# A change to a kernel

A Trainium2 kernel in raw Bass. Each change is traced through the code before it is run; then its result is given, and at the end why.

## The inputs

From the reference program:

~~~python
kernel_name = 'mk_conv_seq_d2_conv_nchw32_r4_f5168c'
~~~

The reference program's inputs, by name, type and shape:

~~~text
x: float32 [16, 32, 32, 32]
L0_conv_w1: float32 [32, 32, 3, 3]
L0_conv_b1: float32 [32]
L0_conv_w2: float32 [32, 64, 3, 3]
L0_conv_b2: float32 [32]
L0_conv_w3: float32 [32, 96, 3, 3]
L0_conv_b3: float32 [32]
L0_conv_w4: float32 [32, 128, 3, 3]
L0_conv_b4: float32 [32]
L0_conv_w5: float32 [32, 160, 3, 3]
L0_conv_b5: float32 [32]
L0_conv_w6: float32 [32, 160, 3, 3]
L0_conv_b6: float32 [32]
L0_conv_H: float32 [32, 32]
L1_conv_w1: float32 [192, 32, 1, 1]
L1_conv_w2: float32 [192, 1, 3, 3]
L1_conv_w3: float32 [32, 192, 1, 1]
~~~

## The kernel

This version passes the check below. Parts that the changes do not touch are left out, as marked.

~~~python
import numpy as np
import concourse.bass as bass
from concourse import mybir
from contextlib import ExitStack
F32 = mybir.dt.float32
F32R = mybir.dt.float32r
F16 = mybir.dt.float16
BF16 = mybir.dt.bfloat16
ALU = mybir.AluOpType
ACT = mybir.ActivationFunctionType
AX = mybir.AxisListType
B, C, S = 16, 32, 32
PX = S * S
NP = 128
PAIRS = B // 2
BATCH = 4
NB = B // BATCH
PLANES = 192
NG = PLANES // C
# ... lines 20 to 22 left out
MAGIC = 12582912.0
IN_BF16 = MAGIC + 0x4340
ZERO = 192.0
HALF = 512
GRANT = 4
MADE = 12
ROWS = 8
RUN = 2 * S
# ... lines 31 to 35 left out
PH = S // 2
FS = PH + 1
FIELD = FS * FS
CUT = 386
SLOT = 3 * CUT
# ... lines 41 to 45 left out
MIX = 9 * C
# ... lines 47 to 50 left out
def by_rows(pixels):
    return pixels.rearrange("p (a l b) -> p a b l", l=S, b=2)
# ... lines 53 to 58 left out
def dense_block(nc, block, semaphore, x_res, x_pads, x_mix, w_conv, bias, w_mix, h_cols, h_rows, b6, w_int, ident_in, keep):
    with ExitStack() as ctx:
        def sb(name, shape, dt=F32):
            return ctx.enter_context(nc.sbuf_tensor(name, shape, dt))
        sem = semaphore
# ... lines 64 to 69 left out
        hc = sb("hc", [NP, 3, S])
        hr = sb("hr", [96, S])
        bias_sb = sb("bias_sb", [NP, 4])
        b6_sb = sb("b6_sb", [NP, 1])
        ident, ones = keep.ident, keep.ones
        w2_sum = sb("w2_sum", [NP, NG])
        stat, top, top_d, inv = sb("stat", [NP, 3]), sb("top", [3, 1]), sb("top_d", [3, 3]), sb("inv", [NP, 3])
        x_own = [[sb(f"x_own{p}{u}", [NP, ROWS, RUN]) for u in range(2)] for p in range(2)]
        D = [[sb(f"D{f}{u}", [NP, 2, ROWS, RUN], F32R) for u in range(2)] for f in range(4)]
        r = [sb(f"r{u}", [64, 8, 2, S]) for u in range(2)]
        part = [sb(f"part{u}", [64, 8, 2, S]) for u in range(2)]
        F = [sb(f"F{u}", [NP, 2, HALF]) for u in range(2)]
        F_hl = [sb(f"F_hl{u}", [NP, 2, 2, HALF], F32R) for u in range(2)]
        X4 = [sb(f"X4{u}", [96, 2, HALF], F32R) for u in range(2)]
        Y = sb("Y", [NP, 2, 8, MIX])
        mix_raw = Y[:, 0, 0:2]
        Zt = sb("Zt", [96, 2, PX])
        St = sb("St", [NP, 2, PX // 4])
        xb = [sb(f"xb{p}", [NP, 2, PX // 4]) for p in range(2)]
        sums_ps = ctx.enter_context(nc.psum_tensor("sums_ps", [NP, 4, HALF], F32))
        mix_ps = ctx.enter_context(nc.psum_tensor("mix_ps", [NP, 4, HALF], F32))
# ... lines 91 to 110 left out
        s1_begun, s1_done, zt_done = sem("s1_begun"), sem("s1_done"), sem("zt_done")
        s3_done, st_done, sum_done = sem("s3_done"), sem("st_done"), sem("sum_done")
        xb_in = [sem(f"xb_in{p}") for p in range(2)]
        mx_done = keep.mx_done
        int_in, id_in, stat_ready, stat_turned = sem("int_in"), sem("id_in"), sem("stat_ready"), sem("stat_turned")
# ... lines 116 to 128 left out
        def conv_sums(s, u):
            return (mix_ps if is_first(s) else sums_ps)[:, 2 * u:2 * u + 2]
        def own_sum(s, u, f):
            return conv_sums(s, u)[64:NP, (f - 1) // 2, :]
        def side_sums(s, u, f):
            if f == 4:
                return conv_sums(s, u)[:, 0, :]
            return sums_ps[:, 2 * u + 1, :] if is_first(s) else mix_ps[:, u, :]
        def banks(p, u):
            return sums_ps if not u and is_before_last(p) else mix_ps
# ... lines 139 to 144 left out
        def is_last(s):
            return isinstance(s, int) and s == PAIRS
        def is_before_last(s):
            return isinstance(s, int) and s == PAIRS - 1
        def mixed(p, u):
            at = 0 if is_before_last(p) else PX // 4 * u
            return banks(p, u)[0:96, :, at:at + PX // 4] if is_before_last(p) else mix_ps[0:96, :, at:at + PX // 4]
        def no_next(s):
            return isinstance(s, int) and s >= PAIRS - 1
        @block.sync
        def _(sp):
# ... lines 156 to 187 left out
            sp.dma_start(hr[:], h_rows).then_inc(h_in, 16)
            sp.dma_start(mix_raw.rearrange("p k m -> p (k m)"), w_mix).then_inc(mix_in, 16)
            sp.dma_start(b6_sb[:], b6).then_inc(c_in, 16)
            sp.dma_start(ident[:], ident_in).then_inc(id_in, 16)
            def step(s, odd, batch):
# ... lines 193 to 225 left out
                sp.wait_ge(mx_done, p + GRANT)
# ... lines 227 to 229 left out
        def _(pool):
# ... lines 231 to 234 left out
            nc.gpsimd.memset(keep.c2_most[:], 0.0).then_inc(keep.made, 1)
            pool.wait_ge(w_quantised, 1)
            w_q = keep.w_q
            for g in range(NG):
                pool.wait_ge(own_ready[1], (2 + g // 3) * 3 + 1)
                values = w_q[:, W3:WX].rearrange("p (g t) -> p g t", t=16)[:, g, :]
                nc.gpsimd.tensor_tensor(
                    out=keep.diag[:, g], in0=keep.blocks[:].unsqueeze(1).broadcast_to([NP, 16, C]),
                    in1=values.unsqueeze(2).broadcast_to([NP, 16, C]), op=ALU.mult).then_inc(keep.made, 1)
            w3 = w_q[:, W1:W3].rearrange("p (g m) -> p g m", m=NP)
            pool.wait_ge(own_ready[1], 4 * 3 + 1)
            for half in (0, 64):
                nc.gpsimd.tensor_copy(keep.w3_swap[:, :, half:half + 64], w3[:, :, 64 - half:NP - half])\
                    .then_inc(keep.made, 1)
        @block.scalar
        def _(act):
# ... lines 251 to 289 left out
            def high_4(s, u):
# ... lines 291 to 293 left out
                for h in range(2):
                    k = slice(32 * h, 32 * h + 32)
                    last = nc.scalar.activation(X4[u][k, h], part[u][k].rearrange("p a b l -> p (a b l)"), ACT.Relu)
                last.then_inc(x4_hi[u], 1)
            def copy_4(u):
                for h in range(2):
                    k = slice(32 * h, 32 * h + 32)
                    last = nc.scalar.activation(X4[u][64:96, h], part[u][k].rearrange("p a b l -> p (a b l)"),
                                                ACT.Relu)
                last.then_inc(x4_copied[u], 1)
            def take_mix(p, u, groups=range(8)):
                n = p * 2 + u
                act.wait_ge(s1_done, p + GRANT)
                for g in groups:
                    act.wait_ge(y_done, n * 8 + g + 1)
                    nc.scalar.activation(Y[:, u, g], banks(p, u)[:, g % 4, 0:MIX], ACT.Copy).then_inc(y_out, 1)
# ... lines 310 to 331 left out
            def step(s, odd, batch):
# ... lines 333 to 369 left out
                if not is_before_last(s):
                    copy_4(1)
            steps(act, step)
            act.wait_ge(sum_done, 2 * PAIRS - 2)
            for q in range(4):
                nc.scalar.activation(fields_phase(keep, NB - 1, 0, q), values_phase(keep, NB - 1, 0, q), ACT.Copy)
            act.wait_ge(sum_done, 2 * PAIRS)
            for q in range(4):
                last = nc.scalar.activation(fields_phase(keep, NB - 1, 2, q), values_phase(keep, NB - 1, 2, q),
                                            ACT.Copy)
            last.then_inc(keep.last_fields, 1)
        @block.vector
        def _(dve):
            for free in (zt_done, st_done, mx_done):
                dve.sem_inc(free, GRANT)
# ... lines 385 to 392 left out
            def split_2(s, u):
                dve.wait_ge(high2_done[u], s + 1)
                for b in range(2):
                    last = nc.vector.scalar_tensor_tensor(
                        out=own(2, u, 1)[:, :, b, :], in0=part[u][:, :, b, :], scalar=0.0,
                        in1=own(2, u, 0)[:, :, b, :].bitcast(F32), op0=ALU.max, op1=ALU.subtract)
                last.then_inc(own_ready[u], 1)
# ... lines 400 to 421 left out
            def low_4(s, u):
                dve.wait_ge(x4_hi[u], s + 1)
                for h in range(2):
                    k, low = slice(32 * h, 32 * h + 32), slice(32 - 32 * h, 64 - 32 * h)
                    last = nc.vector.scalar_tensor_tensor(
                        out=X4[u][low, h], in0=part[u][k].rearrange("p a b l -> p (a b l)"), scalar=0.0,
                        in1=X4[u][k, h].bitcast(F32), op0=ALU.max, op1=ALU.subtract)
                last.then_inc(x4_lo[u], 1)
            def turn_s1(p, u):
                n = p * 2 + u
                dve.wait_ge(s1_done, p + (1 + GRANT + (u if is_before_last(p) else 0)))
                dve.wait_ge(s3_done, n + (GRANT - 1))
# ... lines 434 to 439 stand in the diff
                    St[:, u].rearrange("p (l i) -> p l i", i=C),
                    banks(p, u)[:, 2 + u, 0:PX // 4].rearrange("p (o l) -> p l o", o=C)).then_inc(st_done, 1)
            def add_up(p, u, odd, batch):
                m, pair = 2 * (1 - odd) + u, 1 - odd
                if u == 0:
                    dve.wait_ge(c_in, 32)
                    dve.wait_ge(xb_in[pair], (batch + 1) * 16)
                dve.wait_ge(st_done, p * 2 + u + (1 + GRANT))
                st = St[:, u].rearrange("p (l pi i) -> p pi l i", l=PH // 2, pi=2)
                xt = xb[pair][:, u].rearrange("p (l pi i) -> p pi l i", l=PH // 2, pi=2)
                for pi in range(2):
                    for a in range(2):
                        k = slice(64 * a, 64 * a + 64)
                        last = nc.vector.scalar_tensor_tensor(
                            out=keep.values[64 * pi:64 * pi + 64, batch, m, PH // 2 * a:PH // 2 * (a + 1), :],
                            in0=st[k, pi], scalar=b6_sb[k], in1=xt[k, pi], op0=ALU.add, op1=ALU.add)
                last.then_inc(sum_done, 1)
            def largest(p, odd, batch):
                dve.wait_ge(sum_done, p * 2 + 2)
                m = 2 * (1 - odd)
                nc.vector.tensor_reduce(keep.mx[:, bass.ts(p, 1)], keep.values[:, batch, m:m + 2],
                                        AX.XYZ, ALU.max, apply_absolute_value=True).then_inc(mx_done, 1)
            def largest_last(u):
                dve.wait_ge(sum_done, 2 * PAIRS - 1 + u)
                nc.vector.tensor_reduce(keep.mx[:, PAIRS - 1 + u:PAIRS + u], keep.values[:, NB - 1, 2 + u],
                                        AX.XY, ALU.max, apply_absolute_value=True).then_inc(mx_done, 1)
# ... lines 466 to 470 left out
            def link(ins):
                done[0] += 1
                ins.then_inc(chain, 1)
                dve.wait_ge(chain, done[0])
            def weight_peaks():
                w = w_raw[:].rearrange("p n m -> p (n m)")
                dve.wait_ge(int_in, 16)
                nc.vector.tensor_reduce(stat[:, 0:1], w[:, 0:W1], AX.X, ALU.max, apply_absolute_value=True)
                nc.vector.tensor_reduce(stat[:, 1:2], w[:, WX:W2], AX.X, ALU.max, apply_absolute_value=True)
                nc.vector.tensor_reduce(stat[:, 2:3], w[:, W1:W3], AX.X, ALU.max, apply_absolute_value=True)\
                    .then_inc(stat_ready, 1)
            def top_weights():
                dve.wait_ge(stat_turned, 1)
                dve.wait_ge(id_in, 16)
                link(nc.vector.tensor_reduce(top[:], sums_ps[0:3, 1, 0:NP], AX.X, ALU.max))
                nc.vector.tensor_scalar(top_d[:], ident[0:3, 0:3], top[:], None, ALU.mult).then_inc(top_ready, 1)
            def weight_scales():
                dve.wait_ge(spread, 1)
                link(nc.vector.tensor_scalar(keep.w_scale[:], sums_ps[:, 3, HALF - 3:HALF], 1.0 / QMAX, SMALL,
# ... lines 490 to 492 left out
            def quantise_weights():
                w = w_raw[:].rearrange("p n m -> p (n m)")
                for n, (a, b) in enumerate(((0, W1), (W3, W2), (W1, W3))):
                    last = nc.vector.tensor_scalar(w[:, a:b], w[:, a:b], inv[:, n:n + 1], MAGIC,
                                                   ALU.mult, ALU.add)
                link(last)
                link(nc.vector.tensor_scalar(keep.w_q[:], w[:, 0:W2], MAGIC, None, ALU.subtract))
            def sum_weights():
                w_q = keep.w_q
                link(nc.vector.tensor_reduce(w2_sum[:], w_q[:, WX:W2].rearrange("p (g t) -> p g t", t=9),
                                             AX.X, ALU.add))
                nc.vector.tensor_scalar(keep.w2_bias[:], w2_sum[:], -ZERO, None, ALU.mult)
                with nc.allow_low_precision("sums of at most 42, exact in bfloat16"):
                    nc.vector.tensor_reduce(keep.w3_sum[:], w_q[:, W1:W3].rearrange("p (g m) -> p m g", m=NP),
                                            AX.X, ALU.add)
                for q in range(4):
                    last = nc.vector.tensor_copy(keep.blocks[32 * q:32 * q + 32],
                                                 ident[32 * q:32 * q + 32, 32 * q:32 * q + 32])
                last.then_inc(w_quantised, 1)
# ... lines 512 to 516 left out
            def low_w(n):
                dve.wait_ge(w_hi, n + 1)
                cols = slice(64 if n in ALONE else 0, NP)
# ... lines 520 to 538 left out
            def step(s, odd, batch):
                p = s - 1
                before = 1 - odd, batch - odd
                if is_last(s):
                    turn_s1(p - 1, 1)
                    turn_back(p - 1, 0)
                    turn_back(p - 1, 1)
                    add_up(p - 1, 0, *before)
                    turn_s1(p, 0)
                    add_up(p - 1, 1, *before)
# ... lines 549 to 556 stand in the diff
                    return
                if is_first(s):
                    dve.wait_ge(zeroed, 2)
                if not is_second(s):
                    split(s, 1, 0)
                    if has_finish(s):
                        turn_s1(p - 1, 1)
                    split(s, 1, 1)
# ... lines 565 to 615 left out
                else:
                    turn_s1(p, 0)
# ... lines 618 to 620 left out
        def _(pe):
            pe.sem_inc(s3_done, GRANT)
            pe.sem_inc(s1_done, GRANT)
            def conv(s, u, f, n, bank, start):
                for d in TAPS:
                    for h, (wp, xp) in enumerate(((0, 0), (0, 1), (1, 0))):
                        last = nc.tensor.matmul(tap_out(conv_sums(s, u)[:, bank, :], d), w_hl[:, wp, n, d, :],
                                                tap_in(D[f][u][:, xp], d), start=start and d == 1 and h == 0,
                                                stop=d == 2 and h == 2, skip_group_check=True)
                return last
# ... lines 631 to 633 left out
            def turn_peaks():
                pe.wait_ge(id_in, 16)
                pe.wait_ge(stat_ready, 1)
                pe.wait_ge(added[0], 1)
                nc.tensor.transpose(sums_ps[0:3, 1, 0:NP], stat[:], ident[:]).then_inc(stat_turned, 1)
            def spread_weights():
                pe.wait_ge(top_ready, 1)
                pe.wait_ge(added[1], 1)
                nc.tensor.matmul(sums_ps[:, 3, HALF - 3:HALF], ones[0:3, :], top_d[:], start=True, stop=True)\
# ... lines 643 to 652 left out
            def conv0_first(u):
                for n, (w, x) in enumerate(((0, 0), (1, 0), (0, 1))):
# ... lines 655 to 661 left out
                    for d in TAPS:
                        last = nc.tensor.matmul(tap_out(conv_sums(0, u)[:, 0, :], d), w_hl[:, w, 0, d, :],
                                                tap_in(D[0][u][:, x], d), start=n == 0 and d == 1,
                                                stop=n == 2 and d == 2, skip_group_check=True)
                last.then_inc(conv0_done[u], 1)
# ... lines 667 to 669 left out
            def conv_alone(s, u, f, n):
                weights(s, n + 1)
                for d in TAPS:
                    for w, x in ((0, 1), (1, 0)):
                        last = nc.tensor.matmul(tap_out(side_sums(s, u, f), d), w_hl[:, w, n, d, :],
                                                tap_in(D[f - 1][u][:, x], d), start=d == 1 and w == 0,
                                                stop=d == 2 and w == 1, skip_group_check=True)
                last.then_inc(conv_done[u], 1)
# ... lines 678 to 692 left out
            def mix_ready(p, u):
                pe.wait_ge(f_lo[u], p + 1)
                if banks(p, u) is not sums_ps:
                    for done in (zt_done, st_done) if u else (zt_done,):
                        pe.wait_ge(done, p * 2 + GRANT)
# ... lines 698 to 700 left out
            def mix_rows(p, u, g):
                h, k = g // 4, slice(NP * (g % 4), NP * (g % 4) + NP)
                if g >= 4:
                    pe.wait_ge(y_out, (p * 2 + u) * 8 + (g - 3))
                elif banks(p, u) is sums_ps and g % 2 == 0:
                    pe.wait_ge(added[g // 2], 2 * PAIRS)
                y = banks(p, u)[:, g % 4, 0:MIX]
                for n, (wp, xp) in enumerate(((0, 0), (0, 1), (1, 0))):
                    nc.tensor.matmul(y, F_hl[u][:, xp, h, k], mix_hl[:, wp],
                                     start=n == 0, stop=False, skip_group_check=True)
            def mix_x4(p, u, g):
                nc.tensor.matmul(banks(p, u)[:, g % 4, 0:MIX], X4[u][:, g // 4, NP * (g % 4):NP * (g % 4) + NP],
                                 mix4_hl[:], start=False, stop=True, skip_group_check=True).then_inc(y_done, 1)
# ... lines 714 to 723 left out
            def stage1(p, *us):
                pe.wait_ge(y_out, p * 16 + 8 * (us[-1] + 1))
                pe.sem_inc(s1_begun, 1)
                out = banks(p, us[0])
                for d in range(3):
                    for j in range(4):
                        k = slice(32 * j, 32 * j + 32)
                        for dy in range(3):
                            at = 96 * d + 32 * dy
                            y = Y[k, us[0]:us[-1] + 1, :, at:at + 32].rearrange("k u g o -> k (u g) o")
                            last = nc.tensor.matmul(out[32 * dy:32 * dy + 32, j, 0:PX // 4 * len(us)], hc[k, d], y,
                                                    start=d == 0, stop=d == 2, skip_group_check=True)
                last.then_inc(s1_done, 1)
            def stage3(p, u):
                pe.wait_ge(zt_done, p * 2 + (u + 1 + GRANT))
                zt = Zt[:, u, :].rearrange("p (o q l) -> p q o l", q=4, o=C)
                for q in range(4):
# ... lines 741 to 746 stand in the diff
                                     skip_group_check=True)
            def step(s, odd, batch):
                p = s - 1
                dct = not is_first(s)
                if is_last(s):
                    mix_ready(p, 0)
                    for g in range(4):
# ... lines 754 to 760 left out
                    pe.wait_ge(zt_done, p * 2 + GRANT)
                    for u in range(2):
                        stage3(p - 1, u)
                    stage1(p, 0)
                    mix_ready(p, 1)
                    mix_x4_ready(p, 1)
                    for g in range(4):
                        mix_rows(p, 1, g)
                        mix_x4(p, 1, g)
                    stage3(p, 0)
                    for g in range(4, 8):
                        mix_rows(p, 1, g)
                        mix_x4(p, 1, g)
# ... lines 774 to 781 stand in the diff
                    pe.wait_ge(sum_done, p * 2 + 2)
                    idle(1)
                    return
                if is_first(s):
                    conv0_first(0)
                    conv0_first(1)
                    conv0_on(0, 0)
                    conv0_on(0, 1)
# ... lines 790 to 809 left out
                if has_finish(s):
                    pe.wait_ge(y_out, p * 16 + 8)
                    stage3(p - 1, 0)
                    stage3(p - 1, 1)
# ... lines 814 to 827 left out
            for _ in range(8):
                nc.tensor.matmul(mix_ps[:, 3, 0:NP], ones[:], ones[:], start=True, stop=True)
            steps(pe, step)
def quantised_block(nc, block, semaphore, out, keep):
    w_q, fields, ident, ones = keep.w_q, keep.fields, keep.ident, keep.ones
    minus_zero, zero_pt, c2_most, w3_swap, diag = (
        keep.minus_zero, keep.zero_pt, keep.c2_most, keep.w3_swap, keep.diag)
    with ExitStack() as ctx:
        def sb(name, shape, dt=F32):
            return ctx.enter_context(nc.sbuf_tensor("q_" + name, shape, dt))
        def sem(name):
            return semaphore("q_" + name)
        stat = sb("stat", [NP, 3])
        top = sb("top", [1, 3])
        sc = sb("sc", [NP, 3, 5])
        last_scale = sb("last_scale", [NP, 1])
        w1_bias = sb("w1_bias", [NP, NG])
        xq = sb("xq", [NP, NB, SLOT])
        x_low = xq[:].bitcast(BF16).rearrange("p b (n k) -> p (b n) k", k=2)[:, :, 0]
        I = sb("I", [NP, NG, NB, SLOT], F16)
        by_tile = I[:].rearrange("p g b (k n) -> p (g b k n)", n=CUT).rearrange("p (t n) -> p t n", n=2 * CUT)
# ... lines 849 to 857 stand in the diff
        turned_ps, spread_ps = ps[:, 6], ps[:, 7]
        chain = sem("chain")
        stat_ready, turned, top_ready, spread = sem("stat_ready"), sem("turned"), sem("top_ready"), sem("spread")
        scale_ready, scaled, inverse = sem("scale_ready"), sem("scaled"), sem("inverse")
        xq_ready, xq_act = sem("xq_ready"), sem("xq_act")
        w1_summed, w1_bias_ready = sem("w1_summed"), sem("w1_bias_ready")
        c1_folded, c2_folded = sem("c1_folded"), sem("c2_folded")
        c2_last, c2_last_dve, c2_relu = sem("c2_last"), sem("c2_last_dve"), sem("c2_relu")
        c2_half = sem("c2_half")
        c1_done, c1_out, c1_out_dve = sem("c1_done"), sem("c1_out"), sem("c1_out_dve")
# ... lines 868 to 874 left out
        def _(sp):
            for b in range(NB):
                for n, (h, cols) in enumerate(c3_pieces(b)):
                    sp.wait_ge(c3_out, 2 * b + n + 1)
                    at = slice(HALF * h + cols.start, HALF * h + cols.stop)
# ... lines 880 to 884 left out
        def _(act):
            act.sem_inc(c2_out, GRANT)
# ... lines 887 to 900 left out
            with act.Fori(0, NG - 1) as g:
                for b in range(NB):
                    act.wait_ge(c2_done, g * NB + (b + 1))
                    nc.scalar.activation(I[:, g, b, 0:PX], ps[:, 2 * b:2 * b + 2].rearrange("p k n -> p (k n)"),
                                         ACT.Relu, bias=keep.w2_bias[:, bass.ts(g, 1)]).then_inc(c2_out, 1)
            for b in (0, 2):
                act.wait_ge(c2_done, (NG - 1) * NB + (b + 1))
                for h in range(2):
                    at = slice(HALF * h, HALF * h + HALF)
                    nc.scalar.activation(I[:, NG - 1, b, at], ps[:, 2 * b + h], ACT.Relu,
                                         bias=keep.w2_bias[:, NG - 1:NG]).then_inc(c2_last, 1)
                act.wait_ge(c2_last_dve, b // 2 + 1)
                nc.scalar.activation(I[:, NG - 1, b + 1, 0:PX], I[:, NG - 1, b + 1, 0:PX], ACT.Relu).then_inc(c2_relu, 1)
            act.wait_ge(c2_relu, 2)
            act.wait_ge(scale_ready, 3)
            for b in range(NB):
                mine = slice(5 if b == 0 else 4, NG)
                nc.scalar.activation(Iq[:, mine, b, 0:PX], I[:, mine, b, 0:PX], ACT.Identity, bias=zero_pt[:],
                                     scale=sc[:, 2, 3:4]).then_inc(q3_act, 1)
        @block.vector
        def _(dve):
            dve.sem_inc(c2_folded, GRANT)
            done = [0]
            def link(ins):
                done[0] += 1
                ins.then_inc(chain, 1)
                dve.wait_ge(chain, done[0])
            def rescale(n, between=None):
                v = sc[:, n]
                if n:
                    dve.wait_ge(scaled, n)
# ... lines 932 to 938 stand in the diff
                dve.wait_ge(spread, n + 1)
                if n:
                    link(nc.vector.tensor_scalar(v[:, 1:2], spread_ps[:, 0:1], v[:, 0:1], SMALL * QMAX,
                                                 ALU.mult, ALU.max))
                    nc.vector.reciprocal(v[:, 4:5], v[:, 1:2]).then_inc(inverse, 1)
                    nc.vector.tensor_scalar(v[:, 2:3], v[:, 1:2], 1.0 / QMAX, None, ALU.mult).then_inc(scaled, 1)
                    dve.wait_ge(inverse, n)
                    nc.vector.scalar_tensor_tensor(out=v[:, 3:4], in0=v[:, 4:5], scalar=QMAX, in1=v[:, 0:1],
                                                   op0=ALU.mult, op1=ALU.mult).then_inc(scale_ready, 1)
                else:
                    nc.vector.tensor_scalar(v[:, 2:3], spread_ps[:, 0:1], 1.0 / QMAX, SMALL,
                                            ALU.mult, ALU.max).then_inc(scaled, 1)
                    dve.wait_ge(scaled, 1)
                    nc.vector.reciprocal(v[:, 3:4], v[:, 2:3]).then_inc(scale_ready, 1)
                dve.wait_ge(scale_ready, n + 1)
            def keep_w1_bias():
# ... lines 955 to 962 stand in the diff
                                        ALU.mult, ALU.add).then_inc(xq_ready, 1)
            def fold_pair(i):
                dve.wait_ge(c1_out, 2 * i + 2)
                if i == 1:
                    nc.vector.tensor_tensor(out=c1_most[:], in0=c1_pair(by_tile, 0), in1=c1_pair(by_tile, 1),
                                            op=ALU.max).then_inc(c1_folded, 1)
                else:
                    dve.wait_ge(c1_folded, i - 1)
                    nc.vector.tensor_tensor(out=c1_most[:], in0=c1_most[:], in1=c1_pair(by_tile, i),
                                            op=ALU.max).then_inc(c1_folded, 1)
            since = 1
            for m, n in enumerate(C1_DVE):
                until = sum(pair[1] < n - 2 for pair in C1_PAIRS)
                for i in range(since, until):
                    fold_pair(i)
# ... lines 978 to 984 stand in the diff
                dve.wait_ge(c1_out, len(C1_ACT) - 1 + n)
                dve.wait_ge(c1_folded, len(C1_PAIRS) - 1)
                nc.vector.tensor_tensor(out=c1_most[:, n], in0=c1_most[:, n],
                                        in1=by_tile[:, C1_ACT[n - 2]], op=ALU.max).then_inc(c1_folded, 1)
# ... lines 989 to 998 stand in the diff
                for at, ready in ((slice(0, two), q2_first), (slice(two, SLOT), q2_ready)):
                    for b in range(2):
                        nc.vector.tensor_scalar(q2[:, 0, b, at], I[:, 0, b, at], sc[:, 1, 3:4], ZERO,
                                                ALU.mult, ALU.add).then_inc(ready, 1)
            def quantise(g, par, batches=range(NB)):
                for b in batches:
                    nc.vector.tensor_scalar(q2[:, par, b], I[:, g, b, :], sc[:, 1, 3:4], ZERO,
                                            ALU.mult, ALU.add).then_inc(q2_ready, 1)
            def peaks(g):
                for b in range(NB):
                    dve.wait_ge(c2_out, g * NB + (b + 1 + GRANT))
                    dve.wait_ge(c2_folded, g * NB + (b - 1 + GRANT))
                    most = c2_most[:, b % 2]
                    nc.vector.tensor_tensor(out=most, in0=most, in1=I[:, g, b, 0:PX],
                                            op=ALU.max).then_inc(c2_folded, 1)
            def last_peaks(g):
                for b in range(NB):
                    dve.wait_ge(c2_out, g * NB + (b + 1 + GRANT))
                    dve.wait_ge(c2_folded, g * NB + ((b - 1 if b < 2 else b) + GRANT))
                    most = c2_most[:, b % 2 if b < 2 else 0]
                    nc.vector.tensor_tensor(out=most, in0=most, in1=I[:, g, b, 0:PX],
                                            op=ALU.max).then_inc(c2_folded, 1)
                    if b == 1:
                        dve.wait_ge(c2_folded, g * NB + (2 + GRANT))
                        link(nc.vector.tensor_tensor(out=c2_most[:, 0], in0=c2_most[:, 0], in1=c2_most[:, 1],
                                                     op=ALU.max))
            def take_last(b):
# ... lines 1026 to 1032 stand in the diff
                link(nc.vector.tensor_tensor(out=c2_most[:, 0], in0=c2_most[:, 0], in1=I[:, NG - 1, 0, 0:PX],
                                             op=ALU.max))
                link(nc.vector.tensor_tensor(out=c2_most[:, 1, 0:HALF], in0=c2_most[:, 0, 0:HALF],
                                             in1=c2_most[:, 0, HALF:PX], op=ALU.max))
            def fold_third():
                most = c2_most[:, 1, 0:HALF]
                for h in range(2):
# ... lines 1040 to 1048 stand in the diff
            with dve.Fori(0, NG // 2 - 1) as k:
                for par in range(2):
                    peaks(k * 2 + par)
                    quantise(k * 2 + (par + 2), par)
            last_peaks(NG - 2)
            take_last(1)
            fold_first()
# ... lines 1056 to 1062 stand in the diff
                    if b >= 2:
                        dve.wait_ge(stored[b % 2][h], 16)
                    dve.wait_ge(c3_done, 2 * b + n + 1)
                    at = slice(HALF * h + cols.start, HALF * h + cols.stop)
                    nc.vector.scalar_tensor_tensor(
                        out=res[:, b % 2, at], in0=c3_home(ps, b, n), scalar=last_scale[:],
                        in1=keep.values[:, b].rearrange("p m l i -> p (m l i)")[:, at],
                        op0=ALU.mult, op1=ALU.add).then_inc(c3_out, 1)
            for b in range(NB):
                for mine in (slice(0, 2), slice(2, 5)) if b == 0 else (slice(0, 4),):
                    nc.vector.tensor_scalar(Iq[:, mine, b, 0:PX], I[:, mine, b, 0:PX], sc[:, 2, 3:4], ZERO,
                                            ALU.mult, ALU.add).then_inc(q3_ready, 1)
                if b == 0:
                    dve.wait_ge(scaled, 3)
                    nc.vector.tensor_tensor(out=last_scale[:], in0=sc[:, 2, 2:3], in1=keep.w_scale[:, 2:3],
                                            op=ALU.mult).then_inc(scale_read, 1)
                    dve.wait_ge(scale_read, 1)
                if b:
                    add_result(b - 1)
            add_result(NB - 1)
# ... lines 1083 to 1090 stand in the diff
                nc.tensor.matmul(spread_ps[:, 0:1], ones[0:1, :], top[0:1, n:n + 1],
                                 start=True, stop=True).then_inc(spread, 1)
            def keep_busy(count, bank=5):
                for _ in range(count):
                    nc.tensor.matmul(ps[:, bank], w_q[:, 0:NP], w_q[:, 0:HALF], start=True, stop=True)
            def sum_w1():
                for g in range(NG):
                    last = nc.tensor.matmul(ps[:, 5, g:g + 1], w_q[:, NP * g:NP * g + NP], minus_zero[:, 0:1],
                                            start=True, stop=True)
                last.then_inc(w1_summed, 1)
# ... lines 1101 to 1103 left out
            def offset(n):
                for h in range(2):
                    nc.tensor.matmul(c1_slot(ps, n)[:, h], w_q[:, NP * (n // 6):NP * (n // 6) + NP],
                                     minus_zero[:, 0:CUT], start=True, stop=False, skip_group_check=True)
            for n in C1_AHEAD:
                offset(n)
            for n in range(C1_TILES):
                if n >= 4:
                    mine, out_by = (C1_DVE, c1_out_dve) if n - 4 in C1_DVE else (C1_ACT, c1_out)
# ... lines 1113 to 1119 left out
                for h in range(2):
                    at = CUT * (2 * (n % 6) + h)
                    last = nc.tensor.matmul(c1_slot(ps, n)[:, h], w_q[:, NP * (n // 6):NP * (n // 6) + NP],
                                            x_low[:, at:at + CUT], start=n not in C1_OFFSET, stop=True,
                                            skip_group_check=True)
                last.then_inc(c1_done, 1)
            pe.wait_ge(c1_out_dve, len(C1_DVE))
            for last in range(2, -1, -1):
                pe.wait_ge(c1_out, len(C1_ACT) - last)
# ... lines 1129 to 1135 stand in the diff
            pe.wait_ge(inverse, 1)
            keep_busy(1)
            pe.wait_ge(scale_ready, 2)
            keep_busy(2)
            def c2_pair(g, two):
                par, sets = g % 2, (g * NB + two) // 2
                if g or two:
# ... lines 1143 to 1145 left out
                if g:
                    pe.wait_ge(c2_out, (g - 1) * NB + two + 2 + GRANT)
                for n, quarter in enumerate(zip(*(c2_tile(row, col) for row in range(2) for col in range(2)))):
# ... lines 1149 to 1152 left out
                    for row, col, b, h, pi, u, v, first, final in quarter:
                        rows = slice(64 * row, 64 * row + 64)
# ... lines 1155 to 1157 left out
                        last = nc.tensor.matmul(
# ... lines 1159 to 1161 left out
                            stop=final and row != b, skip_group_check=True)
                        if final and row == b:
                            last.then_inc(c2_half, 1)
                last.then_inc(c2_done, 2)
# ... lines 1166 to 1168 left out
            def zero_points(*banks):
                for bank in banks:
                    nc.tensor.matmul(ps[:, bank], keep.w3_sum[:], minus_zero[:], start=True, stop=False,
                                     skip_group_check=True)
            pe.wait_ge(c2_last, 2)
            pe.wait_ge(c2_last_dve, 1)
# ... lines 1175 to 1180 left out
            pe.wait_ge(c2_last_dve, 2)
            keep_busy(2, 4)
            pe.wait_ge(chain, C2_LINKS)
# ... lines 1184 to 1190 left out
            for b in range(NB):
# ... lines 1192 to 1194 left out
                for n, (h, cols) in enumerate(c3_pieces(b)):
                    bank = c3_home(ps, b, n)
                    if n == 2:
                        pe.wait_ge(c3_out, 1)
                        nc.tensor.matmul(bank, keep.w3_sum[:], minus_zero[:, cols], start=True, stop=False,
                                         skip_group_check=True)
                    for g in range(NG):
# ... lines 1202 to 1206 left out
                        last = nc.tensor.matmul(bank, w3,
                                                Iq[:, g, b, HALF * h + cols.start:HALF * h + cols.stop], start=False,
                                                stop=g == NG - 1, skip_group_check=True)
                    last.then_inc(c3_done, 1)
def c2_tile(row, col):
    for b, h in ((0, 0), (0, 1), (1, 0), (1, 1)) if row == 0 else ((1, 0), (1, 1), (0, 0), (0, 1)):
        pi = col ^ b
        taps = [(u, v) for u in range(2) for v in ((row,) if row == pi else (0, 1))]
        for n, (u, v) in enumerate(taps):
# ... lines 1216 to 1222 stand in the diff
C1_PAIRS = list(zip(C1_ACT[0:-2:2], C1_ACT[1:-2:2]))
C1_OFFSET = C1_DVE + [0, 1, 2, 5, 8, 10, 13, 15, 18, 21, 23, 26, 28, 31, 33, 35]
C1_AHEAD = [0, 1, 2]
def c3_pieces(b):
    whole = slice(0, HALF)
    return [(0, whole), (1, whole)] if b < NB - 1 else [(0, whole), (1, slice(0, HALF // 2)), (1, slice(HALF // 2, HALF))]
def c3_home(ps, b, n):
    return ps[:, 0, 0:HALF // 2] if n == 2 else ps[:, 2 * b + n, c3_pieces(b)[n][1]]
def c1_slot(ps, n):
    return ps[:, 2 * (n % 4):2 * (n % 4) + 2, 0:CUT]
# ... lines 1233 to 1236 left out
    return by_tile[:, a:b + 1:b - a]
class Kept:
    pass
def program(nc, x_res, x_pads, x_mix, w_conv, bias, w_mix, h_cols, h_rows, b6, w_int, ident, out):
    keep = Kept()
    with ExitStack() as ctx:
        def sb(name, shape, dt=F32):
# ... lines 1244 to 1250 stand in the diff
        keep.minus_zero, keep.zero_pt = sb("minus_zero", [NP, HALF], BF16), sb("zero_pt", [NP, 1])
        keep.c2_most = sb("c2_most", [NP, 2, PX], F16)
        keep.w3_swap = sb("w3_swap", [NP, NG, NP], BF16)
        keep.diag = sb("diag", [NP, NG, 16, C], BF16)
        keep.w2_bias = sb("w2_bias", [NP, NG])
        keep.w3_sum = sb("w3_sum", [NP, NP], BF16)
        keep.w_scale = sb("w_scale", [NP, 3])
        keep.w_q = sb("w_q", [NP, W2], BF16)
# ... lines 1259 to 1264 stand in the diff
def lay_out(a):
    f = {n: np.asarray(v) for n, v in a.items()}
    groups = ((0, (1, 2)), (0, (3, 4)), (1, (0, 2)), (1, (3, 4)), (2, (3, 4)), (3, (0, 4)))
    w_conv = np.zeros((4, C, len(groups), 3, 2, 2, C), np.float32)
    for n, (feature, convs) in enumerate(groups):
        for h, conv in enumerate(convs):
            if conv:
                w = f[f"L0_conv_w{conv}"][:, C * feature:C * feature + C]
# ... lines 1273 to 1276 left out
    x_pads = np.zeros((B, 4, C, ROWS, 2, S), np.float32)
    for q, u in enumerate((0, 2, -2, 4)):
        for a, b in np.ndindex(8, 2):
            if 0 <= 4 * a + b + u < S:
# ... lines 1281 to 1283 left out
    w6 = f["L0_conv_w6"].transpose(1, 3, 2, 0).reshape(5, C, MIX)
# ... lines 1285 to 1287 left out
    x_mix = f["x"].reshape(B, C, 8, 2, 2, S).transpose(0, 1, 3, 2, 4, 5)
    H = f["L0_conv_H"]
    order = np.arange(S).reshape(2, PH // 2, 2).transpose(0, 2, 1).reshape(S)
    h_cols = np.zeros((4, S, 3, S), np.float32)
    h_rows = np.zeros((3, S, S), np.float32)
    for d in range(3):
        lo, hi = max(0, 1 - d), min(S, S + 1 - d)
        h_rows[d, :, lo:hi] = H.T[:, lo + d - 1:hi + d - 1]
    h_cols[:] = h_rows.transpose(1, 0, 2)[:, :, order]
    j = np.arange(S).reshape(8, 2, 2).transpose(1, 0, 2).reshape(S)
    h_rows = h_rows[:, j].reshape(3, S, PH, 2).transpose(0, 1, 3, 2)
    b6 = np.tile(f["L0_conv_b6"], 4)[:, None]
    w1 = np.zeros((BATCH, C, NG, BATCH, C), np.float32)
    w3 = np.zeros((BATCH, C, NG, BATCH, C), np.float32)
    for m in range(BATCH):
        w1[m, :, :, m, :] = f["L1_conv_w1"].reshape(NG, C, C).transpose(2, 0, 1)
        w3[m, :, :, m, :] = f["L1_conv_w3"].reshape(C, NG, C).transpose(2, 1, 0)
    w2 = np.tile(f["L1_conv_w2"].reshape(NG, C, 9).transpose(1, 0, 2).reshape(C, NG * 9), (4, 1))
    w_x = np.zeros((2, 2, C, NG, 2, 2, 2, 2), np.float32)
    taps = f["L1_conv_w2"].reshape(NG, C, 3, 3)
# ... lines 1308 to 1312 left out
    x_res = f["x"].reshape(PAIRS, 2, C, PH, 2, 2, PH // 2, 2).transpose(0, 5, 7, 2, 1, 6, 4, 3)
    w_int = np.concatenate([w1.reshape(NP, -1), w3.reshape(NP, -1), w_x.reshape(NP, -1), w2], 1)
    return {
        "x_res": x_res.reshape(PAIRS, NP, 2 * PX // 4), "x_pads": x_pads.reshape(B, NP, DSZ), "w_conv": w_conv.reshape(NP, 6, 3 * NP), "bias": bias,
        "x_mix": x_mix.reshape(B, C, PX), "w_mix": w_mix.reshape(NP, 2 * MIX), "h_cols": h_cols.reshape(NP, 3 * S), "h_rows": h_rows.reshape(96, S),
        "b6": b6, "w_int": w_int,
        "ident": np.eye(NP, dtype=np.float32),
    }
def kernel(**inputs):
# ... lines 1322 to 1331 left out
    got = np.asarray(r.results[0]["out_0"]).reshape(NB, 2, 2, C, BATCH, PH, PH)
    return np.ascontiguousarray(got.transpose(0, 4, 3, 6, 1, 5, 2)).reshape(B, C, S, S)
~~~

## The check

Each version is built for the chip and then run in the instruction-level simulator with its race detector on. The run must end, and the outputs must be finite and agree with the reference within bounds. A version can fail by a data race, a semaphore race, a deadlock, NaN or inf, wrong values, a read of memory that it has not written, or a refusal by the build. The simulator fills memory that was never written with NaN and refuses most reads of bytes that still belong to an earlier tile.

## Change 1, to the kernel above

~~~diff
--- before.py
+++ after.py
@@ -434,6 +434,14 @@
                 nc.vector.transpose(
                     Zt[:, u, :].rearrange("p (o l) -> p o l", l=S),
                     mixed(p, u).rearrange("p j (g o) -> p o g j", o=C)).then_inc(zt_done, 1)
+            def turn_s1_last():
+                dve.wait_ge(s1_done, PAIRS - 1 + (2 + GRANT))
+                dve.wait_ge(s3_done, 2 * PAIRS - 1 + (GRANT - 1))
+                for half in range(2):
+                    o = slice(C // 2 * half, C // 2 * (half + 1))
+                    nc.vector.transpose(
+                        Zt[:, 1, :].rearrange("p (o l) -> p o l", l=S)[:, o],
+                        mixed(PAIRS - 1, 1).rearrange("p j (g o) -> p o g j", o=C)[:, o]).then_inc(zt_done, 1)
             def turn_back(p, u):
                 dve.wait_ge(s3_done, p * 2 + u + (1 + GRANT))
                 nc.vector.transpose(
@@ -549,8 +557,10 @@
                     turn_back(p, 0)
                     add_up(p, 0, odd, batch)
                     largest(p - 1, *before)
-                    turn_s1(p, 1)
+                    turn_s1_last()
                     largest_last(0)
+                    dve.wait_ge(mx_done, GRANT + PAIRS)
+                    nc.vector.tensor_reduce(keep.most[:], keep.mx[:, 0:PAIRS], AX.X, ALU.max).then_inc(keep.most_ready, 1)
                     turn_back(p, 1)
                     add_up(p, 1, odd, batch)
                     largest_last(1)
@@ -741,6 +751,16 @@
                     last = nc.tensor.matmul(banks(p, u)[32 * q:32 * q + 32, 2 + u, 0:PX // 4], hr[:], zt[:, q],
                                             start=True, stop=True, skip_group_check=True)
                 last.then_inc(s3_done, 1)
+            def stage3_last():
+                zt = Zt[:, 1, :].rearrange("p (o q l) -> p q o l", q=4, o=C)
+                for half in range(2):
+                    pe.wait_ge(zt_done, 2 * PAIRS + (half + GRANT))
+                    for q in range(4):
+                        last = nc.tensor.matmul(
+                            banks(PAIRS - 1, 1)[32 * q:32 * q + 32, 3, NP * half:NP * half + NP], hr[:],
+                            zt[:, q, C // 2 * half:C // 2 * (half + 1)], start=True, stop=True,
+                            skip_group_check=True)
+                last.then_inc(s3_done, 1)
             def idle(count):
                 for _ in range(count):
                     nc.tensor.matmul(sums_ps[:, 0], keep.w_q[:, 0:NP], keep.minus_zero[:], start=True, stop=True,
@@ -774,8 +794,8 @@
                     stage1(p, 1)
                     pe.wait_ge(keep.made, MADE)
                     pe.wait_ge(st_done, p * 2 + (1 + GRANT))
-                    idle(5)
-                    stage3(p, 1)
+                    idle(2)
+                    stage3_last()
                     idle(2)
                     pe.wait_ge(st_done, p * 2 + (2 + GRANT))
                     idle(5)
@@ -849,9 +869,9 @@
         x_cuts = xq[:].rearrange("p b (k n) -> p (b k) n", n=CUT)
         f_cuts = fields[:].rearrange("p b (k n) -> p (b k) n", n=CUT)
         Iq = I[:].bitcast(BF16)
-        c1_peak = sb("c1_peak", [NP, len(C1_DVE) + 1])
+        c1_tree = sb("c1_tree", [NP, TREE + len(C1_DVE)], F16)
         c1_most = sb("c1_most", [NP, 2, 2 * CUT], F16)
-        c2_peak = sb("c2_peak", [NP, 3])
+        c2_tree = sb("c2_tree", [NP, HALF // 2 + 2], F16)
         q2 = sb("q2", [NP, 2, NB, SLOT], BF16)
         res = sb("res", [NP, 2, BATCH * PH * PH])
         ps = ctx.enter_context(nc.psum_tensor("ps", [NP, 8, HALF], F32))
@@ -932,7 +952,7 @@
                     link(nc.vector.tensor_tensor(out=v[:, 0:1], in0=sc[:, n - 1, 2:3],
                                                  in1=keep.w_scale[:, n - 1:n], op=ALU.mult))
                 dve.wait_ge(turned, n + 1)
-                nc.vector.tensor_reduce(top[0:1, n:n + 1], turned_ps[0:1, 0:NP], AX.X, ALU.max)\
+                nc.vector.tensor_reduce(top[0:1, n:n + 1], turned_ps[0:1, 0:NP if n else 2 * NP], AX.X, ALU.max)\
                     .then_inc(top_ready, 1)
                 if between:
                     between()
@@ -955,8 +975,6 @@
                 dve.wait_ge(w1_summed, 1)
                 nc.vector.tensor_copy(w1_bias[:], ps[:, 5, 0:NG]).then_inc(w1_bias_ready, 1)
             dve.wait_ge(keep.made, MADE)
-            dve.wait_ge(keep.mx_done, GRANT + PAIRS + 1)
-            nc.vector.tensor_reduce(stat[:, 0:1], keep.mx[:], AX.X, ALU.max).then_inc(stat_ready, 1)
             rescale(0, between=keep_w1_bias)
             for cuts in (slice(0, 2), slice(2, 6), slice(6, 9)):
                 nc.vector.tensor_scalar(x_cuts[:, cuts], f_cuts[:, cuts], sc[:, 0, 3:4], IN_BF16,
@@ -978,7 +996,7 @@
                 since = max(since, until)
                 dve.wait_ge(c1_done, n + 1)
                 nc.vector.tensor_scalar(c1_tile(by_tile, n), c1_slot(ps, n), 0.0, 0.0, ALU.max, ALU.max,
-                                        accum_out=c1_peak[:, m:m + 1]).then_inc(c1_out_dve, 1)
+                                        accum_out=c1_tree[:, TREE + m:TREE + m + 1]).then_inc(c1_out_dve, 1)
             for i in range(since, len(C1_PAIRS)):
                 fold_pair(i)
             for n in range(2):
@@ -989,10 +1007,9 @@
             dve.wait_ge(c1_out_dve, len(C1_DVE))
             dve.wait_ge(c1_folded, len(C1_PAIRS) + 1)
             link(nc.vector.tensor_tensor(out=c1_most[:, 0], in0=c1_most[:, 0], in1=c1_most[:, 1], op=ALU.max))
-            link(nc.vector.tensor_tensor(out=c1_most[:, 1, 0:CUT], in0=c1_most[:, 0, 0:CUT],
+            link(nc.vector.tensor_tensor(out=c1_tree[:, 0:TREE], in0=c1_most[:, 0, 0:CUT],
                                          in1=c1_most[:, 0, CUT:2 * CUT], op=ALU.max))
-            link(nc.vector.tensor_reduce(c1_peak[:, len(C1_DVE):], c1_most[:, 1, 0:CUT], AX.X, ALU.max))
-            nc.vector.tensor_reduce(stat[:, 1:2], c1_peak[:], AX.X, ALU.max).then_inc(stat_ready, 1)
+            nc.vector.tensor_reduce(stat[:, 1:2], c1_tree[:], AX.X, ALU.max).then_inc(stat_ready, 1)
             rescale(1)
             def quantise_halves():
                 two = 2 * FIELD
@@ -1026,7 +1043,7 @@
                 dve.wait_ge(c2_done, (NG - 1) * NB + (b + 1))
                 nc.vector.tensor_scalar(I[:, NG - 1, b, 0:PX], ps[:, 2 * b:2 * b + 2].rearrange("p k n -> p (k n)"),
                                         keep.w2_bias[:, NG - 1:NG], 0.0, ALU.add, ALU.max,
-                                        accum_out=c2_peak[:, b // 2:b // 2 + 1]).then_inc(c2_last_dve, 1)
+                                        accum_out=c2_tree[:, (HALF + b) // 2:(HALF + b) // 2 + 1]).then_inc(c2_last_dve, 1)
             def fold_first():
                 dve.wait_ge(c2_last, 2)
                 dve.wait_ge(c2_folded, (NG - 1) * NB + GRANT)
@@ -1040,9 +1057,8 @@
                     dve.wait_ge(c2_last, 3 + h)
                     link(nc.vector.tensor_tensor(out=most, in0=most,
                                                  in1=I[:, NG - 1, 2, HALF * h:HALF * h + HALF], op=ALU.max))
-                link(nc.vector.tensor_tensor(out=c2_most[:, 0, 0:HALF // 2], in0=most[:, 0:HALF // 2],
+                link(nc.vector.tensor_tensor(out=c2_tree[:, 0:HALF // 2], in0=most[:, 0:HALF // 2],
                                              in1=most[:, HALF // 2:HALF], op=ALU.max))
-                link(nc.vector.tensor_reduce(c2_peak[:, 2:3], c2_most[:, 0, 0:HALF // 2], AX.X, ALU.max))
             quantise_halves()
             quantise(0, 0, range(2, NB))
             quantise(1, 1)
@@ -1056,7 +1072,7 @@
             take_last(3)
             fold_third()
             dve.wait_ge(c2_last_dve, 2)
-            nc.vector.tensor_reduce(stat[:, 2:3], c2_peak[:], AX.X, ALU.max).then_inc(stat_ready, 1)
+            nc.vector.tensor_reduce(stat[:, 2:3], c2_tree[:], AX.X, ALU.max).then_inc(stat_ready, 1)
             rescale(2)
             def add_result(b):
                 for n, (h, cols) in enumerate(c3_pieces(b)):
@@ -1083,8 +1099,15 @@
         @block.tensor
         def _(pe):
             def spread_stat(n, between=None):
-                pe.wait_ge(stat_ready, n + 1)
-                nc.tensor.transpose(turned_ps[0:1, 0:NP], stat[:, n:n + 1], ident[:]).then_inc(turned, 1)
+                if n:
+                    pe.wait_ge(stat_ready, n)
+                    nc.tensor.transpose(turned_ps[0:1, 0:NP], stat[:, n:n + 1], ident[:]).then_inc(turned, 1)
+                else:
+                    pe.wait_ge(keep.most_ready, 1)
+                    nc.tensor.transpose(turned_ps[0:1, 0:NP], keep.most[:], ident[:])
+                    pe.wait_ge(keep.mx_done, GRANT + PAIRS + 1)
+                    nc.tensor.transpose(turned_ps[0:1, NP:2 * NP], keep.mx[:, PAIRS:PAIRS + 1], ident[:])\
+                        .then_inc(turned, 1)
                 if between:
                     between()
                 pe.wait_ge(top_ready, n + 1)
@@ -1129,7 +1152,7 @@
                 keep_busy(2, 1)
             pe.wait_ge(c1_folded, len(C1_PAIRS) + 1)
             keep_busy(2)
-            for links in range(LINKS + 1, LINKS + 4):
+            for links in range(LINKS + 1, LINKS + 3):
                 pe.wait_ge(chain, links)
                 keep_busy(1)
             spread_stat(1, between=lambda: keep_busy(2))
@@ -1216,7 +1239,8 @@
             yield row, col, b, h, pi, u, v, n == 0, n == len(taps) - 1
 C2_TURNS = {4: 2, 8: 6, 10: 8}
 LINKS = 0
-C2_LINKS = LINKS + 10
+C2_LINKS = LINKS + 8
+TREE = CUT
 C1_TILES = 6 * NG
 C1_DVE = [3, 7, 11, 16, 20, 25, 29, 32]
 C1_ACT = [n for n in range(C1_TILES) if n not in C1_DVE]
@@ -1244,7 +1268,7 @@
             return ctx.enter_context(nc.sbuf_tensor(name, shape, dt))
         keep.fields = sb("fields", [NP, NB, SLOT])
         keep.values = sb("values", [NP, NB, BATCH, PH, PH])
-        keep.mx = sb("mx", [NP, PAIRS + 1])
+        keep.mx, keep.most = sb("mx", [NP, PAIRS + 1]), sb("most", [NP, 1])
         keep.ident, keep.ones = sb("ident", [NP, NP]), sb("ones", [NP, NP])
         keep.magic = sb("magic", [NP, 1])
         keep.blocks = sb("blocks", [NP, C], BF16)
@@ -1259,6 +1283,7 @@
         def semaphore(name):
             return ctx.enter_context(nc.semaphore(name))
         keep.made, keep.last_fields, keep.mx_done = semaphore("made"), semaphore("last_fields"), semaphore("mx_done")
+        keep.most_ready = semaphore("most_ready")
         block = ctx.enter_context(nc.Block())
         dense_block(nc, block, semaphore, x_res, x_pads, x_mix, w_conv, bias, w_mix, h_cols, h_rows, b6, w_int, ident, keep)
         quantised_block(nc, block, semaphore, out, keep)
~~~

### Trace

**Step 1, inventory.**
- `turn_s1_last` (vector): two half transposes from `mixed(15, 1)` into `Zt[:, 1]`, each incrementing `zt_done`.
- Last vector step: calls it, then reduces `mx[:, 0:16]` into `keep.most` and increments `most_ready`.
- `stage3_last` (tensor): two column halves into `banks(15, 1)`, bank index 3, with one `s3_done`. The idle count before it drops from 5 to 2.
- `c1_peak` and `c2_peak` become F16 trees, `[NP, 394]` and `[NP, 258]`.
- `rescale(0)` reduces 256 columns of `turned_ps`. The vector `stat[:, 0:1]` reduce and its `mx_done` wait go.
- `accum_out` targets move into the trees. One chain link goes in the c1 fold and one in `fold_third`.
- `spread_stat`: new branch for n = 0; `stat_ready` thresholds fall by one.
- `range(LINKS+1, LINKS+3)`, `C2_LINKS = LINKS + 8`, `TREE = CUT`, `keep.most`, `keep.most_ready`.

**Step 2, shapes of the halves.** `mixed(15, 1)`: `is_before_last(15)` holds, so `at = 0`. `banks(15, 1)` has u = 1, so `not u` is false and it is `mix_ps`. The source is `mix_ps[0:96, 0:4, 0:256]`, viewed as p o g j with o = 32, g = 8. A half is [96, 16, 8, 4], 512 elements, and its destination is [96, 16, 32]. The Trainium skill says the VectorE transpose works on independent 32×32 blocks, and one o is one block (g·j = 32), so cutting by o moves the same blocks as before. Shapes agree.

**Step 3, `zt_done` counts.** The vector engine grants 4, and the 31 earlier `turn_s1` calls give 35. The first half makes 36, the second 37. `stage3_last` waits `2 * PAIRS + (half + GRANT)`: 36 for half 0, 37 for half 1. The old `stage3(15, 1)` waited 30 + 1 + 1 + 4 = 36. So half 0 is released by the first transpose alone, with its o 0..15 of `Zt` ready, and half 1 by the second. The reads of `Zt` are covered.

**Step 4, what the half 0 matmuls write.** `banks(PAIRS - 1, 1)[32 * q:32 * q + 32, 3, NP * half:NP * half + NP]`. For half 0 and q = 0..3 this is `mix_ps` bank index 3, columns 0:128, partitions 0..127 over the four q. The moving operand `zt[:, q, 0:16]` is 16 × 8 = 128 columns, so the width is legal.

Question: does anything still need those PSUM words at that moment? The data being transposed comes from `stage1(p, 1)`, which writes `out[32 * dy:32 * dy + 32, j, 0:PX // 4 * len(us)]` with `out = banks(15, 1)` = `mix_ps`, j = 0..3, columns 0:256. The j = 3 part lies in bank index 3, columns 0:256, partitions 0..95. The columns are (g o), column = 32g + o.

The second transpose takes o = 16..31 for every g and j. At j = 3 it reads bank 3 columns 16..31, 48..63, 80..95 and 112..127 (g = 0..3), and the same pattern above 128. The first four runs are inside the 0:128 that half 0 overwrites.

**Step 5, is there an order between them?** The second transpose follows the first on the vector queue and increments `zt_done` to 37. The tensor queue before half 0 has `pe.wait_ge(st_done, p * 2 + (1 + GRANT))`, that is 35, which `turn_back(15, 0)` meets before `turn_s1_last` begins; then `idle(2)`, which writes `sums_ps` bank 0; then the wait for 36. None of these involves the second transpose. The wait for 37 stands after the four half 0 matmuls in program order. So a VectorE read of `mix_ps` bank 3, partitions 0..95, and a TensorE write of the same words are unordered.

The skill's PSUM page adds that a TensorE write and a VectorE access on one bank × quadrant at the same time is itself a collision, even at disjoint columns; here even the bytes overlap. Before the change the single whole transpose preceded the only increment to 36, so the bank was free. The split has lost that.

**Step 6, does timing hide it?** The second transpose is queued directly behind the first, with no wait between them, and covers 512 elements per partition. The matmuls are released when the first one completes. They fall in the same window, and if the write lands first the second half reads stage 3 results in place of stage 1 sums.

**Step 7, reuse by `most`.** `largest` runs for p = 0..14 (15 increments), and `largest_last(0)` makes 16. The new reduce waits `GRANT + PAIRS` = 20, so columns 0..15 are written. `largest_last(1)` writes column 16 and takes the count to 21, which `spread_stat(0)` awaits before transposing that column. Every byte of `most` and `mx[:, 16]` has a writer before its reader.

**Step 8, turned columns.** Both n = 0 transposes go to `turned_ps` at columns 0:128 and 128:256 of one bank, partition 0. The second may clear `has_written` bits but not data, by the PSUM page. Only the second increments `turned`; matmuls complete in program order on TensorE, so both have landed. The 256-wide reduce reads written words. The tensor queue has earlier waited `sum_done` for 32, after `turn_back(15, 1)`, so reuse of those banks is ordered.

**Step 9, counters and trees.** `stat_ready` now rises only for n = 1, 2, matching waits of 1 and 2. The c1 fold has two links before its final reduce, matching `range(1, 3)`. Two links fewer in all turn `C2_LINKS` from 10 into 8. `c1_tree` has columns 0:386 from the fold and 386..393 from the eight `accum_out` writes, awaited by `c1_out_dve`. `c2_tree` columns 256 and 257 come from b = 1 and 3: (512+1)//2 = 256, (512+3)//2 = 257. All are written. Whether the builder objects to an F16 `accum_out` of a maximum is not printed; a maximum does not accumulate rounding.

**Step 10, weighing.** Steps 7 to 9 close. Step 5 does not: on every schedule the half 0 matmuls and the second half transpose share `mix_ps` bank 3 without an ordering semaphore. Wrong values would be a consequence, but the race detector meets the unordered pair first. The forecast is a data race on PSUM, with a small chance of a build refusal over the F16 accumulator.

Verdict before the run: it fails with a data race (chance of passing: 6 in 100).

### Result

The version failed with a data race.

~~~text
PsumBankConflict: PSUM bank conflict (core 0): PE WRITE(mix_ps) and the earlier DVE READ(mix_ps) both use PSUM bank 7, partitions 0-31, and nothing orders them: the earlier instruction is DVE instruction #388 and engine PE is only synchronized with DVE instructions through #387.
Prior Instruction I-2055 : DVE StreamTranspose out=[dt.float32@Zt_set+1536:[[2048, 96], [1, 512]]] in=[dt.float32@mix_ps_set+16:[[2048, 96], [1, 16], [32, 8], [512, 4]]]  update:S[zt_done]++1
Current Instruction I-3677 :  PE Matmult wait:S[zt_done]>=20 out=[dt.float32@mix_ps_set+1536:[[2048, 32], [1, 128]]] in=[dt.float32@Zt_set+1024:[[2048, 96], [32, 16], [1, 8]], dt.float32@hr_set:[[32, 96], [1, 32]]] start_tensor_calc=True stop_tensor_calc=True tile_size=(128, 32) tile_position=(0, 0) 
~~~

## Trying a fix

Step 5 found it. DVE #388 is the second half transpose, reading `mix_ps`; PE knows only #387, the first half. `PAIRS` is 8, so its wait is 20, not 36. Half 0 needs a free bank: `sums_ps` index 3 keeps the split, and `turn_back` must follow.

~~~diff
--- before.py
+++ after.py
@@ -447,5 +447,6 @@
                 nc.vector.transpose(
                     St[:, u].rearrange("p (l i) -> p l i", i=C),
-                    banks(p, u)[:, 2 + u, 0:PX // 4].rearrange("p (o l) -> p l o", o=C)).then_inc(st_done, 1)
+                    (sums_ps if is_before_last(p) else banks(p, u))[:, 2 + u, 0:PX // 4]
+                    .rearrange("p (o l) -> p l o", o=C)).then_inc(st_done, 1)
             def add_up(p, u, odd, batch):
                 m, pair = 2 * (1 - odd) + u, 1 - odd
@@ -758,5 +759,5 @@
                     for q in range(4):
                         last = nc.tensor.matmul(
-                            banks(PAIRS - 1, 1)[32 * q:32 * q + 32, 3, NP * half:NP * half + NP], hr[:],
+                            sums_ps[32 * q:32 * q + 32, 3, NP * half:NP * half + NP], hr[:],
                             zt[:, q, C // 2 * half:C // 2 * (half + 1)], start=True, stop=True,
                             skip_group_check=True)
~~~

The last vector read of `sums_ps` index 3 is `turn_s1(7, 0)`, which `stage3(7, 0)` already awaited. The idle matmuls use index 0. `turn_back(7, 1)` reads the new home after `s3_done` reaches 20, and the wait for `sum_done` at 16 precedes the bank's reuse by `ps`. No count changes. What remains is a fault hidden behind the first, most likely in the F16 trees or the two peak transposes. Chance of passing: 87 in 100.

The patched version passed the check.

The run confirms that both halves can write `sums_ps` index 3; the patched version was not run on a chip. The patch cures the fault: stage 3 no longer writes what the second transpose reads. It keeps the split and its overlap and adds no wait. The two hunks were tested together. Waiting for `zt_done` at 21 before half 0 would also order the accesses, but give up that overlap.

## Why change 1 failed

A TensorE write and a VectorE read on one PSUM bank and quadrant must be ordered; the detector's message and the Trainium skill's PSUM page give the rule. Before the change, one whole transpose preceded the single increment that released `stage3(p, 1)`, so its bank was free. That page reports an error and wrong reads on a chip, so there the run could end with that error and wrong values if the two overlap in time.

The trace in hindsight. Steps 4 and 5 decided it. The trace took `PAIRS` as 16; `B // 2` is 8. Its numbers are therefore false:

- Step 1, "`mx[:, 0:16]`": 0:8.
- Steps 1 to 5 and step 8, pair "15": 7.
- Step 3, "31 earlier" giving 35, then 36 and 37: 15 earlier giving 19, then 20 and 21; the old wait was 14 + 1 + 1 + 4 = 20.
- Step 5, `st_done` "35": 19; its 36 and 37 likewise 20 and 21.
- Step 7, "p = 0..14 (15 increments)", 16, 20, columns 0..15, column 16, 21: p = 0..6 (7), 8, 12, columns 0..7, column 8, 13.
- Step 8, "`sum_done` for 32": 16.

The patched version settles for the check step 9's F16 `accum_out` doubt. Step 6's timing was not measured.

To carry over. When one PSUM read is split so that a consumer can start after the first part, check whether the consumer's output lies in a bank and quadrant that the later part still reads with nothing to order the two, not only whether its inputs are ready.
